# A change to a kernel

A Trainium2 kernel in raw Bass. Each change is traced through the code before it is run; then its result is given, and at the end why.

## The inputs

From the reference program:

~~~python
kernel_name = 'mk_gnn_preln_d4_gnn_r32_b95f37'
~~~

The reference program's inputs, by name, type and shape:

~~~text
x: float32 [3125, 256]
src: int32 [50000]
dst: int32 [50000]
edge_type_16: int32 [50000]
L0_gnn_W1: float32 [256, 256]
L0_gnn_b1: float32 [256]
L0_gnn_W2: float32 [256, 256]
L0_gnn_b2: float32 [256]
L0_gnn_a: float32 [1]
L1_gnn_relvectors: float32 [16, 256]
L1_gnn_w_ih: float32 [768, 256]
L1_gnn_w_hh: float32 [768, 256]
L1_gnn_b_ih: float32 [768]
L1_gnn_b_hh: float32 [768]
L2_gnn_W: float32 [256, 256]
L2_gnn_b: float32 [256]
L2_gnn_gamma: float32 [256]
L2_gnn_beta: float32 [256]
L3_gnn_weight: float32 [256, 256]
L3_gnn_attn_l: float32 [4, 64]
L3_gnn_attn_r: float32 [4, 64]
~~~

## The kernel

This version passes the check below. Parts that the changes do not touch are left out, as marked.

~~~python
import math
from collections import namedtuple
from contextlib import ExitStack
import concourse.bass as bass
from concourse import mybir
F32, BF16, F16 = mybir.dt.float32, mybir.dt.bfloat16, mybir.dt.float16
F8, I32, U32, U16 = mybir.dt.float8e4, mybir.dt.int32, mybir.dt.uint32, mybir.dt.uint16
ALU = mybir.AluOpType
ACT = mybir.ActivationFunctionType
AX = mybir.AxisListType
NODES, EDGES, FEAT, RELS, HEADS = 3125, 50000, 256, 16, 4
P = 125
TILES = NODES // P
CHUNKS = EDGES // P
PITCH = 128
ROW = TILES * PITCH
WORDS = PITCH // 4
WIN = 25
WPT = P // WIN
WINDOWS = NODES // WIN
KEYS = TILES * WIN
HALF_A = 13
QUAD, BULK = 4, 8
KW = 640
RELW = 160
HALVES = 314
EVEN, ODD = float(0x38), float(0x3800)
SLOT = 128
BATCH = 5
def capacities():
    out = []
    for n in range(WINDOWS):
        share = math.sqrt((n + 1) / WINDOWS) - math.sqrt(n / WINDOWS)
        mean = EDGES * share
        out.append(math.ceil((mean + 5 * math.sqrt(mean * (1 - share))) / SLOT))
    return out
CAP = capacities()
FIRST = [sum(CAP[:n]) for n in range(WINDOWS + 1)]
SLOTS = FIRST[WINDOWS]
GROUPS = -(-SLOTS // SLOT)
PADDED = EDGES + (max(CAP) + 1) * SLOT
# ... lines 42 to 74 left out
        self.eng, self.sem, self.per_tile, self.n = eng, sem, per_tile, 0
# ... lines 76 to 79 left out
    def link(self, ins):
        self.n += 1
        assert self.n <= self.per_tile
        ins.then_inc(self.sem, 1)
        self.eng.wait_ge(self.sem, self.base + self.n)
        return self
class Kernel:
    def __init__(self, nc, ctx, d):
# ... lines 88 to 93 left out
        self.adj_all = sb("adj", [128, TILES, ROW], F8)
        self.adj = self.adj_all[0:P, :, :]
# ... lines 96 to 163 left out
        quads = [self.big[:, QUAD * KW * n:QUAD * KW * (n + 1)] for n in range(2)] + [flat8[:, 0:QUAD * KW]]
        self.key_half, self.key_byte = (self.big[:, 2 * QUAD * KW + 4 * GROUPS * SLOT * n:2 * QUAD * KW + 4 * GROUPS * SLOT * (n + 1)]
                                        .bitcast(F32) for n in range(2))
        self.hot_keys = [q.rearrange("p (u n) -> p u n", u=QUAD) for q in quads]
# ... lines 168 to 170 left out
        at = 4 * QUAD * KW
        self.iota_keys = self.big[:, at:at + 2 * KW].bitcast(F16)
        self.iota_lo = self.big[:, at + 2 * KW:at + 2 * KW + 512].bitcast(F32)
        at = 4 * FEAT
        self.key_hi = self.work[:, at:at + GROUPS * SLOT]
        at += GROUPS * SLOT
        self.key_low = self.work[:, at:at + 3 * GROUPS * SLOT // 2].bitcast(F16).rearrange("p (k s) -> p k s", k=3)
        at += 3 * GROUPS * SLOT // 2
# ... lines 179 to 182 left out
    def sem(self, name):
        self.phase_sems.append(self.nc.alloc_semaphore(name=name))
        return self.phase_sems[-1]
# ... lines 186 to 197 left out
def edge_sums(k, name, x, key, other, value, outdegree=False):
# ... lines 199 to 209 left out
    with nc.Block() as block:
# ... lines 211 to 245 left out
        def _(dve):
            def run(general):
# ... lines 248 to 251 left out
                with dve.Fori(0, TILES) as i:
                    with dve.Fori(0, CHUNKS // DEEP) as h:
                        for slot in range(DEEP):
# ... lines 255 to 258 left out
                            v.tensor_scalar(oh[slot], iota[:, 0:P], keyf[slot], offset[:, bass.ds(i, 1)],
                                            ALU.subtract, ALU.is_equal).then_inc(hot, 1)
# ... lines 261 to 310 left out
def main(k, built):
# ... lines 312 to 316 left out
    slots = k.big[0:P, :].rearrange("p (t j c) -> p t j c", t=4, c=PITCH)
    cols = k.adj.rearrange("p j (t c) -> p j t c", c=PITCH)
# ... lines 319 to 339 left out
    D = sems("deg_", "plus_one root pads")
# ... lines 341 to 347 left out
    G = sems("gru_", "acc copied turned turned_out product rz read gates pre new x var rstd nmr h hi lo diagonal")
    hold_in = [k.sem(f"gru_hold{n}") for n in range(len(hold))]
    x_in = k.sems("cell_x_in")
    C = sems("gcn_", "acc copied product read var rstd x var2 rstd2 nmr2 h turned turned_out product_z z left")
# ... lines 352 to 357 left out
    flat = k.adj[:, :, :].rearrange("p t c -> p (t c)")
# ... lines 359 to 371 left out
    def sync(sp):
# ... lines 373 to 413 left out
        sp.wait_ge(built["used"], SLOTS)
# ... lines 415 to 462 left out
    def gpsimd(pool):
# ... lines 464 to 477 left out
        pool.wait_ge(built["used"], SLOTS)
        g.memset(slots[:, :, :, P:PITCH], 0.0).then_inc(D["pads"], 1)
        pool.wait_ge(D["plus_one"], 1)
        g.tensor_tensor(k.dinv[:, 0:TILES], k.dinv[:, 0:TILES], k.mhalf[:, 0:TILES], ALU.pow).then_inc(D["root"], 1)
# ... lines 482 to 495 left out
    def tensor(pe):
        def flip(f):
# ... lines 498 to 503 left out
            for j in range(j0, j1):
                last = pe.matmul(k.ps[0:P, f % 4, (j - j0) * P:(j - j0 + 1) * P], k.adj[:, i, PITCH * j:PITCH * j + P],
# ... lines 506 to 539 left out
        def mean2(i, j0, j1):
            if j0 == 0 and i >= 4:
                pe.wait_ge(M["t"], i - 3)
            for j in range(j0, j1):
                if i == 0 and j in (0, EARLY):
                    pe.wait_ge(A["lo"], EARLY if j == 0 else TILES)
                last = pe.matmul(k.ps[0:P, i % 4, :], k.adj[:, j, PITCH * i:PITCH * i + P], k.pairA[:, j, :],
# ... lines 547 to 581 left out
        def turn_hold(p):
# ... lines 583 to 590 left out
            last.then_inc(G["turned"], 1)
# ... lines 592 to 628 left out
        def turn_h(i):
# ... lines 630 to 635 left out
            last.then_inc(C["turned"], 1)
# ... lines 637 to 716 left out
        for n in range(BATCH):
# ... lines 718 to 720 left out
    def scalar(act):
# ... lines 722 to 773 left out
        def turned_out(p):
            act.wait_ge(G["turned"], p + 1)
# ... lines 776 to 799 left out
        def norm_x(i):
            act.wait_ge(C["nmr2"], i + 1)
            if i >= 2:
                act.wait_ge(C["turned"], i - 1)
            s.activation(k.ho[i % 2][:, :], k.x3[:, i, :], ACT.Relu, bias=k.st2[i % 2][:, 10:11],
                         scale=k.st2[i % 2][:, 9:10]).then_inc(C["h"], 1)
        def turned_h_out(i):
            act.wait_ge(C["turned"], i + 1)
# ... lines 808 to 886 left out
    def vector(dve):
        v = nc.vector
        stt = v.scalar_tensor_tensor
        own = Chain(dve, k.sem("main_own"), 100000).tile(0)
# ... lines 891 to 938 left out
        def overlay(i):
            own.link(v.tensor_tensor(k.over, k.over, k.adj[:, i, :].bitcast(U32), ALU.bitwise_or))
# ... lines 941 to 954 left out
        def low_m(i):
            dve.wait_ge(M["hi"], i + 1)
            v.tensor_tensor(k.pairB[:, i, FEAT:2 * FEAT], k.t[i % 2], k.pairB[:, i, 0:FEAT], ALU.subtract).then_inc(M["lo"], 1)
# ... lines 958 to 979 left out
        def low_h(i):
            dve.wait_ge(B["hi"], i + 1)
            stt(out=k.pairA[:, i, FEAT:2 * FEAT], in0=k.ho[i % 2][:, :], scalar=UP, in1=k.pairA[:, i, 0:FEAT],
                op0=ALU.mult, op1=ALU.subtract).then_inc(B["lo"], 1)
        def biases(i):
# ... lines 985 to 989 left out
            stt(out=k.adj[:, i, PITCH * i:PITCH * i + P], in0=k.ident[:, 0:P], scalar=1.0 / CNT, in1=k.adj[:, i, PITCH * i:PITCH * i + P],
# ... lines 991 to 1034 left out
        dve.wait_ge(D["root"], 1)
# ... lines 1036 to 1057 left out
                low_g(2 * p - 1)
            if p + 1 < NP:
                scale(p + 1)
        own.link(v.tensor_scalar(k.rsD4[:, 0:TILES], k.rsD[:, 0:TILES], UP / CNT, k.gunscale[:, :], ALU.mult, ALU.mult))
        after_g(TILES - 1)
        low_g(TILES - 1)
        dve.wait_ge(built["padded"], 1)
        dve.wait_ge(A["lo"], TILES)
        own.link(v.memset(k.over, 0))
        for i in range(TILES):
            overlay(i)
            combine(i)
            low_m(i)
            if i == 0:
                source_keys()
        ballot()
        skip_bias(0)
        for i in range(TILES):
            after_x(i)
            if i + 1 < TILES:
                skip_bias(i + 1)
            low_h(i)
        for i in range(TILES):
            biases(i)
            if i >= 1:
                cell(i - 1)
            reset(i)
            if i >= 1:
                low_s(i - 1)
        cell(TILES - 1)
        low_s(TILES - 1)
        for i in range(TILES):
            norm_c(i)
        for n, (t0, t1) in enumerate(SPREAD):
            dve.wait_ge(T["spread"], n + 1)
            v.tensor_scalar(equal[:, t0:t1, :], k.ps[0:P, 1 + n % 3, 0:P * (t1 - t0)].rearrange("p (t e) -> p t e", e=P), k.index[0:P, :],
                            None, ALU.is_equal).then_inc(T["equal"], 1)
        dve.wait_ge(T["numbers"], 1)
        here = mask.rearrange("p (e t) -> p e t", t=TILES)
        own.link(v.tensor_tensor(here, k.number[:, 0:TILES].unsqueeze(1).to_broadcast([P, TILES, TILES]),
                                   k.src_key[:, 0, :].unsqueeze(2).to_broadcast([P, TILES, TILES]), ALU.is_equal))
        for n in range(BATCH):
            tiles = slice(5 * n, 5 * n + 5)
            dve.wait_ge(T["found"], n + 1)
            own.link(v.tensor_tensor(picked.rearrange("p (e t h) -> p e t h", e=5, h=HEADS),
                                       k.ps[0:P, 1 + n, 0:500].rearrange("p (e t h) -> p e t h", e=5, h=HEADS),
                                       here[:, tiles, :].unsqueeze(3).to_broadcast([P, 5, TILES, HEADS]), ALU.mult))
            own.link(v.tensor_reduce(al[:, tiles, :], picked.rearrange("p (e t h) -> p e h t", e=5, h=HEADS), AX.X, ALU.add))
        verdict()
        for n, (t0, t1) in enumerate(PART):
            PT = t1 - t0
            a, f, x = al[:, t0:t1, :], far[:, t0:t1, :], k.x3[:, t0:t1, :]
            most = k.st[0][:, 0:PT]
            dve.wait_ge(gathered[n], 16 * PT)
            own.link(v.tensor_tensor(a, a, f[:, :, FEAT:FEAT + HEADS], ALU.add))
            own.link(stt(out=a, in0=a, scalar=0.01, in1=a, op0=ALU.mult, op1=ALU.max))
            own.link(v.tensor_reduce(most, a, AX.X, ALU.max))
            v.tensor_tensor(a, a, most.unsqueeze(2).to_broadcast([P, PT, HEADS]), ALU.subtract).then_inc(T["shifted"], 1)
            dve.wait_ge(T["raised"], n + 1)
            own.link(v.tensor_reduce(most, a, AX.X, ALU.add))
            own.link(v.reciprocal(most, most))
            own.link(v.tensor_tensor(a, a, most.unsqueeze(2).to_broadcast([P, PT, HEADS]), ALU.mult))
            own.link(v.tensor_tensor(near[:, 0:FEAT * PT].rearrange("p (t h c) -> p t h c", h=HEADS, c=DH),
                                       f[:, :, 0:FEAT].rearrange("p t (h c) -> p t h c", h=HEADS),
                                       a.unsqueeze(3).to_broadcast([P, PT, HEADS, DH]), ALU.mult))
            sums = total[:, 0:DH * PT].rearrange("p (t c) -> p t c", c=DH)
            own.link(v.tensor_reduce(sums, near[:, 0:FEAT * PT].rearrange("p (t h c) -> p t c h", h=HEADS, c=DH), AX.X, ALU.add))
            v.tensor_tensor(x.rearrange("p t (h c) -> p t h c", h=HEADS), x.rearrange("p t (h c) -> p t h c", h=HEADS),
                            sums.unsqueeze(2).to_broadcast([P, PT, HEADS, DH]), ALU.add).then_inc(T["done"], 1)
    return Stage(sync, gpsimd, vector, scalar, tensor)
def build(k):
    nc, d = k.nc, k.d
    last_in, row_in = k.sem("build_last_in"), nc.alloc_semaphore(name="build_row_in")
    x_in = [k.sem(f"build_x{n}") for n in range(BATCH)]
    small_in, rel_in, h_out = k.sem("build_small_in"), k.sem("build_rel_in"), k.sem("build_h_out")
    iotas, runs, padded = k.sem("build_iotas"), k.sem("build_runs"), k.sem("build_padded")
    first_known, start_known, placed, indexed = (k.sem("build_" + n) for n in ("first", "start", "placed", "indexed"))
    edges_in = [nc.alloc_semaphore(name=f"build_edges{g}") for g in range(GROUPS)]
    keyed, turned, key_out = k.sem("build_keyed"), k.sem("build_turned"), k.sem("build_key_out")
    var, rstd, nmr = k.sem("build_var"), k.sem("build_rstd"), k.sem("build_nmr")
# ... lines 1138 to 1143 stand in the diff
    def area(n, width):
        return temp[:, n * SG:n * SG + width]
    raw = temp[:, 0:3 * SG].bitcast(I32).rearrange("p (g e k) -> p g e k", g=GROUPS, k=3)
    raw_rows = temp[:, 0:3 * SG].bitcast(I32).rearrange("p (g n) -> p g n", g=GROUPS)
    tile, lo_key, rel_key, din, hi_key = (area(3 + n, SG).rearrange("p (g e) -> p g e", e=SLOT) for n in range(5))
    win_of, chosen, mark = area(8, SG), area(9, SG), area(10, SG)
    ends, near = area(11, CHUNKS).bitcast(I32), area(12, P).bitcast(I32)
    col = area(13, 64)
    pidx, thresh, count, count_i, near_count, before, at2 = (col[:, n:n + 1] for n in (0, 1, 2, 3, 4, 5, 6))
    rhs = col[:, 8:10]
    slot_at, slot_f, slot_i = col[:, 10:10 + GROUPS], col[:, 20:20 + GROUPS], col[:, 30:30 + GROUPS].bitcast(I32)
    where = col[:, 40:40 + 2 * GROUPS].rearrange("p (g k) -> p g k", k=2)
    stats = k.ln[:, 0:6 * TILES].rearrange("p (t k) -> p t k", k=6)
    moments = k.ln[:, 6 * TILES:8 * TILES].rearrange("p (t k) -> p t k", k=2)
    neg_mean, spread, dev, shift = (k.ln[:, n * TILES:(n + 1) * TILES] for n in (8, 9, 10, 11))
    per = TILES // BATCH
    def sync(sp):
        sp.dma_start(ends[0:P, :], d["dstT"][P - 1:P, :].rearrange("o c -> (o c)").partition_broadcast(P)).then_inc(last_in, 16)
        for n in range(BATCH):
            sp.dma_start(k.xall[:, per * n:per * (n + 1), :], d["x"][:, per * n:per * (n + 1), :]).then_inc(x_in[n], 16)
        sp.dma_start(k.rel[:, :], d["relv"][:, :]).then_inc(rel_in, 16)
        for n in range(BATCH):
            sp.wait_ge(h_ready, per * (n + 1))
            settle(sp, k)
            sp.dma_start(d["h0p"][:, per * n:per * (n + 1), :], k.xall[:, per * n:per * (n + 1), :]).then_inc(h_out, 16)
        sp.wait_ge(h_out, 16 * BATCH)
        sp.wait_ge(small_in, 48)
        sp.wait_ge(rel_in, 16)
    def gpsimd(pool):
        g = nc.gpsimd
        def iota(out, pattern, base, step):
            return g.iota(out, pattern=pattern, base=base, channel_multiplier=step, allow_small_or_imprecise_dtypes=True)
        def root(n):
            part = slice(per * n, per * (n + 1))
            pool.wait_ge(var, n + 1)
            g.tensor_tensor(dev[:, part], spread[:, part], k.mhalf[:, part], ALU.pow).then_inc(rstd, 1)
            pool.wait_ge(rstd, n + 1)
            g.tensor_tensor(shift[:, part], neg_mean[:, part], dev[:, part], ALU.mult).then_inc(nmr, 1)
        def gather(n):
            g.indirect_dma_start(raw_rows[:, n, :], None, d["edges"],
                                 bass.IndirectOffsetOnAxis(ap=slot_i[:, n:n + 1], axis=0)).then_inc(edges_in[n], 16)
        iota(thresh, [[0, 1]], 0, WIN)
        iota(pidx, [[0, 1]], 0, 1)
        iota(k.iota_lo, [[1, 128]], 0, 0).then_inc(iotas, 1)
        g.memset(k.mhalf[:, :], -0.5)
        n = 0
        while n < WINDOWS:
            same = 1
            while n + same < WINDOWS and CAP[n + same] == CAP[n]:
                same += 1
            iota(win_of[:, FIRST[n]:FIRST[n + same]], [[1, same], [0, CAP[n]]], n, 0)
            n += same
        g.memset(win_of[:, SLOTS:SG], float(2 * WINDOWS))
        iota(slot_at, [[SLOT * SLOT, GROUPS]], 0, SLOT).then_inc(runs, 1)
        pool.wait_ge(first_known, 1)
        g.indirect_dma_start(near[0:P, :], None, d["dst_rows"],
                             bass.IndirectOffsetOnAxis(ap=count_i[0:P, :].bitcast(I32), axis=0)).then_inc(row_in, 16)
        iota(k.iota_keys, [[1, KW]], 0, 0)
        g.memset(k.ones[:, :], 1.0).then_inc(runs, 1)
        root(0)
# ... lines 1204 to 1219 stand in the diff
        own = Chain(dve, ok, 1000).tile(0)
        def count_of(out, x, y, width):
            return v.tensor_scalar(mark[0:P, 0:width], x, y, 0.0, ALU.is_lt, ALU.add, accum_out=out)
        def moments_of(n):
            dve.wait_ge(x_in[n], 16)
            part = slice(per * n, per * (n + 1))
            for i in range(per * n, per * (n + 1)):
                last = v.bn_stats(stats[:, i, :], k.xall[:, i, :])
            own.link(last)
            for i in range(per * n, per * (n + 1)):
                last = v.bn_aggr(moments[:, i, :], stats[:, i, :])
            own.link(last)
            v.tensor_scalar(neg_mean[:, part], moments[:, part, 0], -1.0, None, ALU.mult)
            v.tensor_scalar(spread[:, part], moments[:, part, 1], EPS, 1.0 / UP ** 2, ALU.add, ALU.mult).then_inc(var, 1)
        def keys(a, b):
            for n in range(a, b):
                dve.wait_ge(edges_in[n], 16)
            g = slice(a, b)
            src, dst, rel = (raw[:, g, :, n] for n in range(3))
            base = where[:, g, 1:2].to_broadcast([128, b - a, SLOT])
            v.tensor_copy(rel_key[:, g, :], rel)
            own.link(v.tensor_tensor(din[:, g, :], dst, base, ALU.subtract))
            own.link(v.tensor_scalar(tile[:, g, :], src, 0.5, 1.0 / P, ALU.add, ALU.mult))
            own.link(v.tensor_scalar(tile[:, g, :], tile[:, g, :], -0.5, None, ALU.add))
            own.link(v.tensor_scalar(tile[:, g, :], tile[:, g, :], 12582912.0, None, ALU.add))
            own.link(v.tensor_scalar(tile[:, g, :], tile[:, g, :], -12582912.0, None, ALU.add))
            stt(out=lo_key[:, g, :], in0=tile[:, g, :], scalar=-float(P), in1=src, op0=ALU.mult, op1=ALU.add)
            stt(out=hi_key[:, g, :], in0=din[:, g, :], scalar=float(TILES), in1=tile[:, g, :], op0=ALU.mult,
                op1=ALU.add).then_inc(keyed, b - a)
        def magnitudes():
            scratch, mag = k.st[1], k.work[:, 0:2 * FEAT].rearrange("f (c n) -> f c n", c=KC)
            absb = k.t[0]
            dve.wait_ge(small_in, 48)
            dve.wait_ge(runs, 2)
            stt(out=mag, in0=k.W1[:, :, :], scalar=-1.0, in1=k.W1[:, :, :], op0=ALU.mult, op1=ALU.max).then_inc(abs_ready, 1)
            stt(out=absb, in0=k.b1[:, :], scalar=-1.0, in1=k.b1[:, :], op0=ALU.mult, op1=ALU.max)
            own.link(stt(out=scratch[:, 1:2], in0=k.slope[:, :], scalar=-1.0, in1=k.slope[:, :], op0=ALU.mult, op1=ALU.max))
            own.link(v.tensor_scalar(scratch[:, 1:2], scratch[:, 1:2], 1.0, None, ALU.max))
        def scales():
            scratch, absb = k.st[1], k.t[0]
            dve.wait_ge(bound, 1)
            own.link(stt(out=absb, in0=k.ps[0:P, 5, 0:FEAT], scalar=16.0, in1=absb, op0=ALU.mult, op1=ALU.add))
            own.link(v.tensor_reduce(scratch[:, 0:1], absb, AX.X, ALU.max))
            own.link(v.tensor_scalar(scratch[:, 0:1], scratch[:, 0:1], scratch[:, 1:2], None, ALU.mult))
            own.link(v.tensor_scalar(scratch[:, 0:1], scratch[:, 0:1], 2.0 ** -60, None, ALU.max))
            own.link(v.tensor_scalar(scratch[:, 2:3].bitcast(I32), scratch[:, 0:1].bitcast(I32), 0x7F800000, None,
                                     ALU.bitwise_and))
            own.link(v.tensor_scalar(scratch[:, 3:4], scratch[:, 2:3], 2.0 ** -14, None, ALU.mult))
            own.link(v.reciprocal(k.gscale[:, :], scratch[:, 3:4]))
            v.tensor_scalar(k.gunscale[:, :], scratch[:, 3:4], CNT, None, ALU.mult)
            own.link(v.tensor_tensor(k.gslope[:, :], k.gscale[:, :], k.slope[:, :], ALU.mult))
        def halves(a, b):
            dve.wait_ge(key_out, b)
            part = slice(SLOT * a, SLOT * b)
            hi, half, byte = k.key_hi[:, part], k.key_half[:, part], k.key_byte[:, part]
            own.link(v.tensor_scalar(half, hi, 0.5, -0.25, ALU.mult, ALU.add))
# ... lines 1276 to 1282 stand in the diff
            part = slice(BULK * m, BULK * (m + 1))
            v.tensor_tensor(k.hot_lo[m % 2], k.iota_keys[:, 0:128].unsqueeze(1).to_broadcast([128, BULK, 128]),
                            k.key_low[:, 0, part].unsqueeze(2).to_broadcast([128, BULK, 128]), ALU.is_equal)
            v.tensor_tensor(k.hot_rel[m % 2].rearrange("p u (a b) -> p u a b", b=32)[:, :, 0:5:4, 0:WIN],
                            k.iota_keys[:, 0:WIN].unsqueeze(1).unsqueeze(1).to_broadcast([128, BULK, 2, WIN]),
                            k.key_low[:, 1:3, part].rearrange("p k u -> p u k").unsqueeze(3).to_broadcast([128, BULK, 2, WIN]),
                            ALU.is_equal)
# ... lines 1290 to 1296 stand in the diff
            last.then_inc(hot, 1)
        def inverse_degree(i):
            dve.wait_ge(deg_in, i + 1)
            v.tensor_copy(k.indeg[:, i:i + 1], k.ps[0:P, 4 + i % 2, 256:257])
            own.link(v.tensor_scalar(k.rsB[:, i:i + 1], k.ps[0:P, 4 + i % 2, 256:257], 1.0, 1.0 / CNT, ALU.max, ALU.mult))
            v.reciprocal(k.rsB[:, i:i + 1], k.rsB[:, i:i + 1]).then_inc(deg_out, 1)
        def combine(i):
            dve.wait_ge(aw_out, i + 1)
            wait_past(dve, lo, i - 1)
            stt(out=k.t[i % 2], in0=k.ps[0:P, 6 + i % 2, FEAT:2 * FEAT], scalar=k.rsB[:, i:i + 1], in1=k.aw[i % 2],
                op0=ALU.mult, op1=ALU.add).then_inc(t_ready, 1)
        v.memset(k.rel_area.bitcast(U32), 0)
        v.memset(k.odeg8[:, :], 0.0)
        dve.wait_ge(iotas, 1)
        own.link(v.tensor_scalar(k.ident_all[:, :], k.iota_lo, pidx, None, ALU.is_equal))
        v.tensor_copy(k.identb[:, :], k.ident)
        dve.wait_ge(last_in, 16)
        own.link(count_of(count[0:P, :], ends[0:P, :], thresh[0:P, :], CHUNKS))
        own.link(v.tensor_scalar(count[0:P, :], count[0:P, :], float(CHUNKS - 1), None, ALU.min))
        v.tensor_copy(count_i[0:P, :].bitcast(I32), count[0:P, :]).then_inc(first_known, 1)
        dve.wait_ge(runs, 1)
        own.link(v.tensor_scalar(chosen[0:P, :], win_of[0:P, :], pidx[0:P, :], None, ALU.is_equal))
        own.link(count_of(before[0:P, :], win_of[0:P, :], pidx[0:P, :], SG))
        moments_of(0)
        dve.wait_ge(row_in, 16)
        v.tensor_copy(rhs[0:P, 1:2], thresh[0:P, :])
        own.link(count_of(near_count[0:P, :], near[0:P, :], thresh[0:P, :], P))
        own.link(stt(out=at2[0:P, :], in0=count[0:P, :], scalar=float(P), in1=near_count[0:P, :], op0=ALU.mult, op1=ALU.add))
        stt(out=rhs[0:P, 0:1], in0=before[0:P, :], scalar=-float(SLOT), in1=at2[0:P, :], op0=ALU.mult,
            op1=ALU.add).then_inc(start_known, 1)
        dve.wait_ge(placed, 1)
        own.link(v.tensor_copy(where, k.ps[:, 4, 0:2 * GROUPS].rearrange("p (g k) -> p g k", k=2)))
        own.link(v.tensor_tensor(slot_f, where[:, :, 0], slot_at, ALU.add))
        own.link(v.tensor_scalar(slot_f, slot_f, float(EDGES), 3.0, ALU.min, ALU.mult))
        v.tensor_copy(slot_i, slot_f).then_inc(indexed, 1)
        magnitudes()
        moments_of(1)
        scales()
        keys(0, 1)
        tile_done, b = [FIRST[WPT * (i + 1)] for i in range(TILES)], 0
        for q in range(-(-SLOTS // QUAD)):
            if q % 2 == 0:
                if q == 0:
                    halves(0, 1)
                if QUAD * q == SLOT:
                    halves(1, GROUPS)
                bulk(q // 2)
            quad(q)
            if q in (3, 6, 10):
                moments_of({3: 2, 6: 3, 10: 4}[q])
            if q == 8:
                keys(1, GROUPS)
            while b < TILES and tile_done[b] <= QUAD * (q + 1):
                if b >= 1:
                    inverse_degree(b - 1)
                if b >= 2:
                    combine(b - 2)
                b += 1
        combine(TILES - 2)
        inverse_degree(TILES - 1)
        combine(TILES - 1)
    def scalar(act):
        s = nc.scalar
        def h(n):
            act.wait_ge(nmr, n + 1)
            for i in range(per * n, per * (n + 1)):
                s.activation(k.xall[:, i, :], k.xall[:, i, :], ACT.Relu, bias=shift[:, i:i + 1],
                             scale=dev[:, i:i + 1]).then_inc(h_own, 1)
                act.wait_ge(h_own, i + 1)
                s.activation(k.pairA[:, i, 0:FEAT], k.xall[:, i, :], ACT.Copy).then_inc(h_ready, 1)
        def key_rows(g):
            act.wait_ge(turned, g + 1)
            ps = k.ps[:, 6 + g % 2, :].rearrange("p (k s) -> p k s", k=4)
            part = slice(SLOT * g, SLOT * (g + 1))
            s.copy(k.key_hi[:, part], ps[:, 0, :])
            s.copy(k.key_low[:, :, part], ps[:, 1:4, :]).then_inc(key_out, 1)
        def evict(n):
            b, q = n // WPT, n % WPT
            act.wait_ge(used, FIRST[n + 1])
            out = k.adj[:, :, PITCH * b + WIN * q:PITCH * b + WIN * (q + 1)]
            for a, (d0, d1) in enumerate(((0, HALF_A), (HALF_A, WIN))):
                last = s.activation(out[:, :, d0:d1], k.ps[0:P, 2 * (n % 2) + a, 0:(d1 - d0) * TILES]
                                    .rearrange("p (n j) -> p j n", j=TILES), ACT.Copy, scale=1.0 / CNT, saturate=False)
            last.then_inc(evicted, 1)
            if q == WPT - 1:
                s.copy(k.CT[:, b, :], k.ps[0:RELS, 4 + b % 2, 0:P]).then_inc(ct_out, 1)
        def scale_high(i):
            act.wait_ge(acc, i + 1)
            act.wait_ge(deg_out, i + 1)
            wait_past(act, t_ready, i - 1)
            s.activation(k.aw[i % 2], k.ps[0:P, 6 + i % 2, 0:FEAT], ACT.Copy, scale=k.rsB[:, i:i + 1]).then_inc(aw_out, 1)
        def split(i):
            if i == 0:
                act.wait_ge(h_low, TILES)
                act.wait_ge(h_out, 16 * BATCH)
            act.wait_ge(t_ready, i + 1)
            s.copy(k.pairB[:, i, 0:FEAT], k.t[i % 2]).then_inc(hi, 1)
        act.dma_start(k.W1[:, :, :], d["W1"].rearrange("(c f) n -> f c n", f=128)).then_inc(small_in, 16)
        act.dma_start(k.b1[:, :], d["b1"].partition_broadcast(P)).then_inc(small_in, 16)
        act.dma_start(k.slope[:, :], d["a"].partition_broadcast(P)).then_inc(small_in, 16)
        h(0)
        key_rows(0)
        h(1)
        h(2)
        for g in range(1, GROUPS):
            key_rows(g)
        for n in range(WINDOWS):
            b, q = n // WPT, n % WPT
            evict(n)
            if n < BATCH - 3:
                h(3 + n)
            if q == 0 and b >= 2:
                scale_high(b - 2)
            if q == 2 and b >= 3:
                split(b - 3)
        split(TILES - 3)
        scale_high(TILES - 2)
        split(TILES - 2)
        scale_high(TILES - 1)
        split(TILES - 1)
    def tensor(pe):
        def agg(i, j0, j1):
            if j0 == 0:
                pe.wait_ge(evicted, WPT * (i + 1))
                if i == 0:
                    pe.wait_ge(h_low, TILES)
                wait_past(pe, t_ready, i - 1)
            for j in range(j0, j1):
                last = pe.matmul(k.ps[0:P, 6 + i % 2, :], k.adj[:, j, PITCH * i:PITCH * i + P], k.pairA[:, j, :],
                                 start=(j == 0), stop=(j == TILES - 1))
            if j1 == TILES:
                last.then_inc(acc, 1)
        def in_degree(i):
            pe.wait_ge(ct_out, i + 1)
            pe.matmul(k.ps[0:P, 4 + i % 2, 256:257], k.CT[:, i, :], k.ones[0:RELS, 0:1], start=True,
                      stop=True).then_inc(deg_in, 1)
        def window(n):
            b, q = n // WPT, n % WPT
            wait_past(pe, evicted, n - 1)
            if q == 0:
                wait_past(pe, deg_out, b - 1)
            bank = 2 * (n % 2)
            for s in range(FIRST[n], FIRST[n + 1]):
                if s == 9 * QUAD:
                    for g in range(1, GROUPS):
# ... lines 1442 to 1447 stand in the diff
                for a, (d0, d1) in enumerate(((0, HALF_A), (HALF_A, WIN))):
                    pe.matmul(k.ps[0:128, bank + a, 0:(d1 - d0) * TILES], low, keys[:, d0 * TILES:d1 * TILES], start=start,
                              stop=True, skip_group_check=True)
                pe.matmul(k.ps[0:128, 4 + b % 2, WIN * q:WIN * (q + 1)], rel[:, 0:128], rel[:, 128:128 + WIN], start=start,
                          stop=True, skip_group_check=True).then_inc(used, 1)
        def turn_keys(g):
            pe.wait_ge(keyed, g + 1)
            wait_past(pe, key_out, g - 1)
            for n, x in enumerate((hi_key, lo_key, rel_key, din)):
                last = pe.transpose(k.ps[:, 6 + g % 2, SLOT * n:SLOT * (n + 1)], x[:, g, :], k.ident_all[:, :])
            last.then_inc(turned, 1)
        pe.wait_ge(start_known, 1)
        for g in range(GROUPS):
            last = pe.matmul(k.ps[:, 4, 2 * g:2 * (g + 1)], chosen[0:P, SLOT * g:SLOT * (g + 1)], rhs[0:P, :], start=True, stop=True)
        last.then_inc(placed, 1)
        pe.wait_ge(abs_ready, 1)
        mag = k.work[:, 0:2 * FEAT].rearrange("f (c n) -> f c n", c=KC)
        for c in range(KC):
            last = pe.matmul(k.ps[0:P, 5, 0:FEAT], k.ones[:, :], mag[:, c, :], start=(c == 0), stop=(c == KC - 1))
        last.then_inc(bound, 1)
        turn_keys(0)
        for n in range(WINDOWS):
            b, q = n // WPT, n % WPT
            window(n)
            if b >= 1:
                if q == 1:
                    in_degree(b - 1)
                    agg(b - 1, 0, 5)
                elif q >= 2:
                    agg(b - 1, *((5, 12), (12, 19), (19, 25))[q - 2])
        in_degree(TILES - 1)
        agg(TILES - 1, 0, TILES)
    return Stage(sync, gpsimd, vector, scalar, tensor), {"used": used, "evicted": evicted, "lo": lo, "padded": padded, "rel_in": rel_in,
                                                         "averaged": t_ready, "degrees": deg_out}
def restore(k):
    nc, d = k.nc, k.d
    loaded, fixed, halved, own, stored = (k.sem("restore_" + n) for n in ("loaded", "fixed", "halved", "own", "stored"))
    with nc.Block() as block:
        @block.sync
        def _(sp):
            sp.dma_start(k.W1[:, :, :], d["W1"].rearrange("(c f) n -> f c n", f=128)).then_inc(fixed, 16)
            sp.dma_start(k.rel[:, :], d["relv"][:, :]).then_inc(fixed, 16)
            for i in range(TILES):
                sp.wait_ge(stored, 16 * i)
                sp.dma_start(k.t[0], d["h0p"][:, i, :]).then_inc(loaded, 16)
                sp.wait_ge(halved, i + 1)
                sp.dma_start(rows(d["h0"], i), k.t[1]).then_inc(stored, 16)
            sp.wait_ge(stored, 16 * TILES)
            sp.wait_ge(fixed, 32)
        @block.vector
        def _(dve):
            v = nc.vector
            chain = Chain(dve, own, 1000).tile(0)
            chain.link(v.memset(k.adj[:, :, :].bitcast(U32), 0))
            for i in range(TILES):
                dve.wait_ge(loaded, 16 * (i + 1))
                chain.link(v.tensor_copy(k.pairA[:, i, 0:FEAT], k.t[0]))
                chain.link(v.tensor_tensor(k.pairA[:, i, FEAT:2 * FEAT], k.t[0], k.pairA[:, i, 0:FEAT], ALU.subtract))
                v.tensor_scalar(k.t[1], k.t[0], 1.0 / UP, None, ALU.mult).then_inc(halved, 1)
def relations(k):
    nc, d = k.nc, k.d
    DEEP = 4
    loaded = [k.sem(f"rel_indexed{m}") for m in range(DEEP)]
    made, hot, summed, out_ready, counted, ok = (k.sem("rel_" + n) for n in ("made", "hot", "summed", "out", "counted", "ok"))
    iota, offset, zero = k.work[0:P, 0:128], k.work[0:P, 128:160], k.work[0:P, 256:512]
    ends = [k.work[0:P, 160 + 2 * n:162 + 2 * n].bitcast(I32) for n in range(DEEP)]
    keyf = [k.work[0:P, 160 + 2 * DEEP + 2 * n:162 + 2 * DEEP + 2 * n] for n in range(DEEP)]
    oh = [k.work[0:P, 512 + 128 * n:512 + 128 * n + P] for n in range(DEEP)]
    rh = [k.work[0:P, 512 + 128 * (DEEP + n):512 + 128 * (DEEP + n) + RELS] for n in range(DEEP)]
    with nc.Block() as block:
        @block.sync
        def _(sp):
            def run(general):
                if not general:
                    return
                with sp.Fori(0, TILES) as i:
                    with sp.Fori(0, CHUNKS // DEEP) as h:
                        for slot in range(DEEP):
                            c = DEEP * h + slot
                            sp.wait_ge(summed, CHUNKS * i + c + 1)
# ... lines 1528 to 1542 left out
        def _(dve):
            def run(general):
# ... lines 1545 to 1548 left out
                with dve.Fori(0, TILES) as i:
                    with dve.Fori(0, CHUNKS // DEEP) as h:
                        for slot in range(DEEP):
# ... lines 1552 to 1555 left out
                            v.tensor_scalar(rh[slot], iota[:, 0:RELS], keyf[slot][:, 1:2], None, ALU.is_equal)
                            v.tensor_scalar(oh[slot], iota[:, 0:P], keyf[slot][:, 0:1], offset[:, bass.ds(i, 1)],
                                            ALU.subtract, ALU.is_equal).then_inc(hot, 1)
# ... lines 1559 to 1596 left out
def degrees(k):
    nc = k.nc
    have_b, root, ok = k.sem("deg2_have_b"), k.sem("deg2_root"), k.sem("deg2_ok")
    n = slice(0, TILES)
    with nc.Block() as block:
        @block.gpsimd
        def _(pool):
            nc.gpsimd.memset(k.big[0:P, 0:2 * ROW].bitcast(U32), 0)
            pool.wait_ge(have_b, 1)
            nc.gpsimd.tensor_tensor(k.dinv[:, n], k.dinv[:, n], k.mhalf[:, n], ALU.pow).then_inc(root, 1)
        @block.vector
        def _(dve):
            v = nc.vector
            v.tensor_scalar(k.dinv[:, n], k.indeg[:, n], 1.0, None, ALU.add).then_inc(have_b, 1)
            dve.wait_ge(root, 1)
# ... lines 1612 to 1708 left out
def aggregate(k, pe, par, half, src, extra_ready=None, columns=None):
    settle(pe, k)
    if columns is None:
        a = k.blk[par][:, :].rearrange("p (j c) -> p j c", c=PITCH)
    else:
        a = k.adj[:, :, PITCH * columns:PITCH * (columns + 1)]
# ... lines 1715 to 1740 left out
def scatter_mean(k, name, src, first):
    nc, d = k.nc, k.d
    S = {n: k.sem(f"{name}_{n}") for n in (
        "row", "flipped", "flip_a", "flip_v", "degree", "scale", "blk", "acc", "aw", "t", "turned", "tT", "product",
# ... lines 1745 to 1751 left out
    GROUPS = [(4 * g, min(4 * g + 4, TILES)) for g in range((TILES + 3) // 4)]
    with nc.Block() as block:
# ... lines 1754 to 1784 left out
        def _(pool):
            def copy_row(i, par, half):
                wait_past(pool, S["flipped"], len(GROUPS) * (i - 1))
                wait_past(pool, S["degree"], i - 1)
                nc.gpsimd.tensor_copy(k.row[par][:, :].bitcast(U32),
                                      k.adj[:, bass.ds(i, 1), :].bitcast(U32).rearrange("p o w -> p (o w)")
                                      ).then_inc(S["row"], 1)
            def root(i, par, half):
                inverse_deviation(k, pool, i, k.st[par], S["var"], S["rstd"], S["nmr"])
            pipelined(pool, [(0, copy_row)] if first else [(3, root)])
        @block.tensor
        def _(pe):
            def run(general):
                def flip(i, par, half):
                    pe.wait_ge(S["row"], i + 1)
                    row = k.row[par][:, :].rearrange("p (j c) -> p j c", c=PITCH)
                    for g, (j0, j1) in enumerate(GROUPS):
# ... lines 1802 to 1817 left out
                def turn_t(i, par, half):
                    pe.wait_ge(S["t"], i + 1)
                    wait_past(pe, S["tT"], i)
                    turn(k, pe, S, i, par, 2, 0, k.t[par], None).then_inc(S["turned"], 1)
# ... lines 1822 to 1828 left out
        def _(act):
            s = nc.scalar
            def flip_out(i, par, half):
                wait_past(act, S["acc"], i - 1)
                wait_slot(act, kept, par, half)
                blk = k.blk[par][:, :].rearrange("p (j c) -> p j c", c=PITCH)
                for g in (0, 2, 4, 6):
                    j0, j1 = GROUPS[g]
                    act.wait_ge(S["flipped"], len(GROUPS) * i + g + 1)
# ... lines 1838 to 1841 left out
            def degree(i, par, half):
# ... lines 1843 to 1845 left out
                row, out = (x[:, :].rearrange("p (j c) -> p j c", c=PITCH)[:, :, 0:P] for x in (k.row[par], k.junk))
# ... lines 1847 to 1860 left out
            def tT_out(i, par, half):
                act.wait_ge(S["turned"], i + 1)
# ... lines 1863 to 1880 left out
        def _(dve):
# ... lines 1882 to 1885 left out
            def flip_out(i, par, half):
                wait_past(dve, S["acc"], i - 1)
                wait_slot(dve, kept, par, half)
                blk = k.blk[par][:, :].rearrange("p (j c) -> p j c", c=PITCH)
                for g in (1, 3, 5):
                    j0, j1 = GROUPS[g]
                    dve.wait_ge(S["flipped"], len(GROUPS) * i + g + 1)
# ... lines 1893 to 1904 left out
            def combine(i, par, half):
                dve.wait_ge(S["aw"], i + 1)
                wait_past(dve, S["turned"], i - 1)
# ... lines 1908 to 1943 left out
            def low_h(i, par, half):
                dve.wait_ge(S["hi"], i + 1)
                stt(out=k.pairA[:, bass.ds(i, 1), FEAT:2 * FEAT], in0=k.ho[par][:, :].unsqueeze(1), scalar=UP,
                    in1=k.pairA[:, bass.ds(i, 1), 0:FEAT], op0=ALU.mult, op1=ALU.subtract).then_inc(S["lo"], 1)
            pipelined(dve, ([(0, flip_out), (0, scale)] if first else []) +
                      [(5, low_g if first else low_h), (agg_lag + 3, after_g if first else after_x),
# ... lines 1950 to 1955 left out
def gru(k):
    nc, d = k.nc, k.d
    S = {n: k.sem("gru_" + n) for n in ("acc", "aw", "t", "turned", "tT", "product", "u", "x", "hi",
# ... lines 1959 to 1965 left out
    with nc.Block() as block:
        @block.sync
        def _(sp):
            def load(i, par, half):
                wait_past(sp, S["turned"], i - 1)
# ... lines 1971 to 1989 left out
        def _(pool):
            def root(i, par, half):
                inverse_deviation(k, pool, i, k.st[par], S["var"], S["rstd"], S["nmr"], k.dinvu)
            pipelined(pool, [(5, root)])
        @block.tensor
        def _(pe):
            def run(general):
# ... lines 1997 to 1999 left out
                def turn_both(i, par, half):
# ... lines 2001 to 2008 left out
                    turn(k, pe, S, i, par, 2 + par, 2 * P, k.hin[par], None).then_inc(S["turned"], 1)
# ... lines 2010 to 2022 left out
        def _(act):
# ... lines 2024 to 2028 left out
            def tT_out(i, par, half):
                act.wait_ge(S["turned"], i + 1)
# ... lines 2031 to 2049 left out
        def _(dve):
# ... lines 2051 to 2053 left out
            def combine(i, par, half):
                dve.wait_ge(S["aw"], i + 1)
                wait_past(dve, S["turned"], i - 1)
# ... lines 2057 to 2083 left out
            def low(i, par, half):
# ... lines 2085 to 2087 left out
            pipelined(dve, [(7, low), (5, cell), (4, reset), (3, biases), (0, combine)])
# ... lines 2089 to 2106 left out
def gcn(k):
    nc, d = k.nc, k.d
    S = {n: k.sem("gcn_" + n) for n in ("acc", "aw", "t", "turned", "tT", "product", "u", "x", "y", "var", "rstd", "nmr", "h",
# ... lines 2110 to 2114 left out
    with nc.Block() as block:
# ... lines 2116 to 2142 left out
        def _(pe):
            def run(general):
# ... lines 2145 to 2147 left out
                def turn_t(i, par, half):
                    pe.wait_ge(S["t"], i + 1)
                    wait_past(pe, S["tT"], i)
                    turn(k, pe, S, i, par, 2, 0, k.t[par], None).then_inc(S["turned"], 1)
# ... lines 2152 to 2166 left out
        def _(act):
# ... lines 2168 to 2173 left out
            def tT_out(i, par, half):
                act.wait_ge(S["turned"], i + 1)
# ... lines 2176 to 2199 left out
        def _(dve):
# ... lines 2201 to 2203 left out
            def combine(i, par, half):
# ... lines 2205 to 2207 left out
                wait_past(dve, S["turned"], i - 1)
# ... lines 2209 to 2234 left out
def attention(k):
# ... lines 2236 to 2240 left out
    far = k.adj[:, :, :].rearrange("p t c -> p (t c)")[:, 0:4 * TILES * ZW].bitcast(F32).rearrange("p (t z) -> p t z", z=ZW)
    prod = k.adj[:, :, :].rearrange("p t c -> p (t c)")[:, 4 * TILES * ZW:4 * TILES * ZW + 4 * PT * FEAT].bitcast(F32)
# ... lines 2243 to 2381 left out
~~~

## The check

Each version is built for the chip and then run in the instruction-level simulator with its race detector on. The run must end, and the outputs must be finite and agree with the reference within bounds. A version can fail by a data race, a semaphore race, a deadlock, NaN or inf, wrong values, a read of memory that it has not written, or a refusal by the build. The simulator fills memory that was never written with NaN and refuses most reads of bytes that still belong to an earlier tile. The race detector takes semaphore waits and drains, with what follows from them, as order. Queue order serves between TensorE's matmuls and transposes, except in the row-tile case below; on another engine it does not order a compute instruction's write after an earlier compute instruction's read, whatever the distance. It also counts as data races, when nothing orders them, two engines on one PSUM bank and 32-partition quadrant, reads included; two matmuls from different row tiles of one tiling mode into one bank and quadrant; and two Pool instructions in which different Q7 cores both read or both write the same 16 partitions, the cores being counted from each operand's start partition. A wait on an engine's compute instruction covers its earlier compute instructions. Most reads of SBUF or PSUM bytes last written under another tensor's name are refused, padding included.

## Change 1, to the kernel above

~~~diff
--- before.py
+++ after.py
@@ -1138,6 +1138,7 @@
     h_own, h_ready, h_low = k.sem("build_h_own"), k.sem("build_h"), k.sem("build_h_low")
     abs_ready, bound, ok = k.sem("build_abs"), k.sem("build_bound"), k.sem("build_ok")
     hot, used, evicted, ct_out = (k.sem("build_" + n) for n in ("hot", "used", "evicted", "ct_out"))
+    halved, fourth = k.sem("build_halved"), k.sem("build_fourth")
     deg_in, deg_out, acc, aw_out, t_ready, hi, lo = (k.sem("build_" + n) for n in ("deg_in", "deg_out", "acc", "aw", "t", "hi", "lo"))
     temp = k.adj_all[:, :, :].rearrange("p t c -> p (t c)").bitcast(F32)
     SG = SLOT * GROUPS
@@ -1204,16 +1205,37 @@
         pool.wait_ge(indexed, 1)
         for n in range(GROUPS):
             gather(n)
-        for n in range(1, BATCH):
-            root(n)
-        for i in range(TILES):
+        root(1)
+        def fourth_of(q):
+            s = QUAD * q + QUAD - 1
+            if QUAD * q == 0:
+                pool.wait_ge(halved, 1)
+            if QUAD * q == SLOT:
+                pool.wait_ge(halved, GROUPS)
+            if q >= 3:
+                pool.wait_ge(used, QUAD * (q - 2))
+            g.tensor_scalar(k.hot_keys[q % 3][:, QUAD - 1, 0:HALVES * 2].bitcast(U16), k.iota_keys[:, 0:HALVES],
+                            k.key_half[:, s:s + 1], k.key_byte[:, s:s + 1], ALU.is_equal, ALU.mult).then_inc(fourth, 1)
+        def low_h(i):
             pool.wait_ge(h_ready, i + 1)
             g.tensor_tensor(k.pairA[:, i, FEAT:2 * FEAT], k.xall[:, i, :], k.pairA[:, i, 0:FEAT], ALU.subtract).then_inc(h_low, 1)
-        pool.wait_ge(turned, GROUPS)
-        g.memset(k.adj.rearrange("p j (t c) -> p j t c", c=PITCH)[:, :, :, P:PITCH], 0.0).then_inc(padded, 1)
-        for i in range(TILES):
+        def low_m(i):
             pool.wait_ge(hi, i + 1)
             g.tensor_tensor(k.pairB[:, i, FEAT:2 * FEAT], k.t[i % 2], k.pairB[:, i, 0:FEAT], ALU.subtract).then_inc(lo, 1)
+        tile_done, low = [FIRST[WPT * (i + 1)] for i in range(TILES)], 0
+        for q in range(-(-SLOTS // QUAD)):
+            fourth_of(q)
+            if q in (3, 6, 10):
+                root({3: 2, 6: 3, 10: 4}[q])
+            if q < TILES:
+                low_h(q)
+            if QUAD * q == SLOT:
+                g.memset(k.adj.rearrange("p j (t c) -> p j t c", c=PITCH)[:, :, :, P:PITCH], 0.0).then_inc(padded, 1)
+            while low + 3 < TILES and tile_done[low + 3] <= QUAD * q:
+                low_m(low)
+                low += 1
+        for i in range(low, TILES):
+            low_m(i)
     def vector(dve):
         v = nc.vector
         stt = v.scalar_tensor_tensor
@@ -1276,7 +1298,8 @@
             own.link(v.tensor_scalar(half, half, 12582912.0, None, ALU.add))
             own.link(v.tensor_scalar(half, half, -12582912.0, None, ALU.add))
             own.link(stt(out=byte, in0=half, scalar=-2.0, in1=hi, op0=ALU.mult, op1=ALU.add))
-            own.link(v.tensor_scalar(byte, byte, ODD - EVEN, EVEN, ALU.mult, ALU.add))
+            v.tensor_scalar(byte, byte, ODD - EVEN, EVEN, ALU.mult, ALU.add).then_inc(halved, b - a)
+            dve.wait_ge(halved, b)
         def bulk(m):
             if m >= 2:
                 dve.wait_ge(used, BULK * (m - 1))
@@ -1290,7 +1313,7 @@
         def quad(q):
             if q >= 3:
                 dve.wait_ge(used, QUAD * (q - 2))
-            for u in range(QUAD):
+            for u in range(QUAD - 1):
                 s = QUAD * q + u
                 last = v.tensor_scalar(k.hot_keys[q % 3][:, u, 0:HALVES * 2].bitcast(U16), k.iota_keys[:, 0:HALVES],
                                        k.key_half[:, s:s + 1], k.key_byte[:, s:s + 1], ALU.is_equal, ALU.mult)
@@ -1442,6 +1465,8 @@
                         turn_keys(g)
                 if s % QUAD == 0 or s == FIRST[n]:
                     pe.wait_ge(hot, s // QUAD + 1)
+                if s % QUAD == QUAD - 1:
+                    pe.wait_ge(fourth, s // QUAD + 1)
                 start = s == FIRST[n]
                 low, keys = k.hot_lo[s // BULK % 2][:, s % BULK, :], k.hot_keys[s // QUAD % 3][:, s % QUAD, :]
                 rel = k.hot_rel[s // BULK % 2][:, s % BULK, :]
~~~

### Trace

1. Hunks in order.
 - Semaphores `halved` and `fourth` are added.
 - Pool: the runs of roots, `h_low`, pad memset and `lo` become one loop over quads. New `fourth_of(q)` writes `hot_keys[q % 3][:, 3, 0:628]`. The wait on `turned` goes.
 - DVE: the last link of `halves` becomes an increment of `halved` by b - a with a wait.
 - `quad` writes three slots instead of four.
 - PE waits on `fourth` at s % 4 == 3.

2. Sizes from `capacities()`. For n = 0 the mean is 4472.1 and the margin 319.1, so 4791.2/128 gives 38. The next values are 17, 13, 11, 10, then 9, 9 (n = 6: 877.7 + 146.8 = 1024.5, just over 1024), 8, 8. After that come 7 for n = 9..11, 6 for 12..17, 5 for 18..29, 4 for 30..55 and 3 for 56..124. The sum is 89 + 18 + 16 + 21 + 36 + 60 + 104 + 207 = 551. So SLOTS = 551, GROUPS = 5, and there are 138 quads, q = 0..137. `tile_done` begins 89, 130, 162, 190 and ends 536, 551.

3. Is the new Pool operand form legal? It has fp16 input from SBUF, two fp32 `[P, 1]` scalars of one dtype, and a 2-byte output in SBUF. No PSUM is touched. The values 0x38 and 0x3800 are exact in fp32. It is the form DVE used, and nothing in the Trainium skill forbids it on GPSIMD.

4. Are its inputs visible? `iota_keys` is written by Pool itself, and same-queue order is not enough across a read. The iota is followed by `g.memset(k.ones...)` with `runs` reaching 2. DVE waits `runs, 2` in `magnitudes()`, before `halves(0, 1)` raises `halved`. Pool waits `halved, 1`, so the path exists. `key_half` is linked before `byte`, and `byte` carries the increment. At q = 32, `halved` must reach 1 + 4 = 5 on both sides. DVE's own reads are covered by `dve.wait_ge(halved, b)`.

5. Buffer reuse. At q = 3 Pool waits used >= 4, and slots 0..3 were the users of `hot_keys[0]`. At q = 50 it waits 192, covering slots 188..191 of q = 47. DVE writes u = 0..2 and Pool u = 3, which are disjoint. PE slot 3 waits fourth >= 1 and slot 547 waits fourth >= 137.

6. Could the interleaving deadlock early? root(1) needs var 2, from `moments_of(1)` before `keys(0, 1)`. root(2) sits after `fourth_of(3)`, which needs used 4; DVE supplies var 3 after quad(3). ACT blocks in h(2) until then, and key_rows(1) is only needed around slot 36. low_h(15) needs h(3), which follows evict(0) at used 38. That requires fourth 9, long issued. low_h(20) needs h(4) after evict(1), used 55, and root(4) was issued at q = 10. low_h(24) follows used 88. PE's wait `h_low, TILES` comes after window(6), at used 107. No cycle here.

7. Could `low_m` deadlock? low_m(0) is reached when 190 <= 4q, q = 48. It needs hi 1 from split(0), after evict(17), whose slots end before 190. PE can run through slot 194 with fourth 48, then needs fourth 49 at slot 195; fourth_of(48) is already issued before low_m(0). combine(i) needs low_m(i-2), reached at `tile_done[i+1]`, while DVE asks for it only near `tile_done[i+2]`, at least 15 slots later. In the tail, low_m(20) goes at q = 134 since 536 <= 536, and low_m(21..24) follow the loop. That chain closes too.

8. Does the pad memset lose its guard with `turned, GROUPS` removed? It runs at q = 32 after `halved` 5. `halves(1, 5)` waits `key_out` 5, and ACT raised that only after `turned` 5. PE's transposes and DVE's key reads in `temp` are therefore over. Evictions write columns below 125 only.

9. The tail of the quad loop. Quad 137 has s = 548, 549, 550 as real slots. `fourth_of(137)` uses s = 551, which is not below SLOTS. PE's loop ends at 550, and 550 % 4 = 2, so `pe.wait_ge(fourth, 138)` is never issued. In the old code this dummy fourth column carried the `hot` increment, so PE's last `used` covered it. Now `used` = 551 can be reached while Pool still writes `hot_keys[137 % 3]` = `hot_keys[2]`, which is `flat8[0:2560]`, and reads `key_half` and `key_byte` column 551 and `iota_keys`. Pool waited only for used 540.

10. Who takes `used` = SLOTS as permission? Main's Pool stream does: `pool.wait_ge(built["used"], SLOTS)`. Before it, low_m(24) waits hi 25, which follows t_ready 25, and combine(24) waited lo 23, so low_m(22) was finished. It comes after `fourth_of(137)`, so Pool is covered. ACT's split(24) and DVE's combine(24) give those engines the same cover.

11. The SP stream has no such cover. Its build part ends with `h_out`, `small_in` and `rel_in`, all unrelated to the last quad. Main then has `sp.wait_ge(built["used"], SLOTS)` and goes on to the left-out lines. On SP, a wait for all one-hot matmuls likely stands before overwriting bytes they or their builders use. If that DMA lands on `flat8` or the key bytes in `big`, nothing orders it after Pool's write or reads for slot 551. The target is not printed, so this part stays an inference.

12. Weighing. Values are unaffected because slot 551 feeds nothing, and deadlock, operand and visibility questions closed. The remaining fault is the unawaited `fourth_of(137)` against SP's transfer released by `used` 551. The detector judges by order, so timing would not hide it. The forecast is a data race, with a pass if the hidden SP target lies elsewhere.

Verdict before the run: it fails with a data race (chance of passing: 36 in 100).

### Result

The version passed the check. It also gave the right result on a Trainium2 chip.

## Why change 1 passed

A near version deadlocked:

~~~text
DeadlockException: Deadlock detected!
simulate(): machine quiescent with 76 timeline(s) still parked — deadlock:
  core 0 I-1653: parked on SemWait { wait: SyncWait { sync_type: semaphore, id: 136, ant_name: Some("build_used"), wait_mode: sem_ge_imm, wait_value: Some(4), wait_reg: None }, receive_overhead_ns: 7 }
  core 0 I-5479: parked on SemWait { wait: SyncWait { sync_type: semaphore, id: 128, ant_name: Some("build_nmr"), wait_mode: sem_ge_imm, wait_value: Some(3), wait_reg: None }, receive_overhead_ns: 8 }
[cut]
~~~

From that version to this one:

~~~diff
--- before.py
+++ after.py
@@ -1206,6 +1206,5 @@
         for n in range(GROUPS):
             gather(n)
-        for n in range(1, BATCH):
-            root(n)
+        root(1)
         def fourth_of(q):
             s = QUAD * q + QUAD - 1
@@ -1227,4 +1226,6 @@
         for q in range(-(-SLOTS // QUAD)):
             fourth_of(q)
+            if q in (3, 6, 10):
+                root({3: 2, 6: 3, 10: 4}[q])
             if q < TILES:
                 low_h(q)
~~~

The likeliest break was a cycle between DVE and Pool, because each fourth one-hot slot now comes from Pool.

PE needs `fourth` 1 at slot 3. DVE's `quad(3)` waits for `used` 4, and `moments_of(2)`, which raises `var` to 3, runs only after `quad(3)`.

The near version ran `root(1)` to `root(4)` before any `fourth_of`. Pool would then stop in `root(2)` on `var` 3, with `fourth` still 0. PE stops at slot 3 and DVE stops on `build_used` 4. The message shows that last wait, and also `build_nmr` 3, which fits ACT in `h(2)`. The Pool and PE waits are inferred, since the message is cut.

Here, of `root(1)` to `root(4)`, only `root(1)` precedes the loop; its `var` 2 comes from `moments_of(1)`, before any quad. `root({3: 2, 6: 3, 10: 4}[q])` follows `fourth_of(3)`, `fourth_of(6)` and `fourth_of(10)`, matching DVE's `if q in (3, 6, 10):`. By `root(2)` Pool has issued four `fourth_of`, so DVE can pass `quad(3)`.

The rule comes from the code: an in-order engine must not wait for a value whose producer needs that engine's later instruction. The old kernel could run all roots first because DVE made all four slots.

The trace in hindsight. Step 6 closed the real risk with the right facts: `root(2)` after `fourth_of(3)`, `var` 3 after `quad(3)`. It omitted that `quad(3)` itself needs `used` 4, hence `fourth` 1.

Steps 11 and 12 went wrong. Step 9 is right that PE never waits for `fourth` 138 and that slot 551 feeds nothing. From `sp.wait_ge(built["used"], SLOTS)`, step 11 then assumed that SP's next transfer touches `flat8` or the key bytes without another wait. No printed line gives such a transfer, and the run with the race detector reports none. What keeps SP apart is not printed. The printed code supported only the weaker statement that Pool, ACT and DVE are covered, as step 10 found through `lo` 23, `t_ready` 25 and `hi` 25. A conflict needs two named accesses, and only one was shown; ranking it above the closed printed paths was the error.

The recount confirms 551 slots, 138 quads and 107 slots through window 6.

To carry over. When part of a loop's production moves to another in-order engine, check each wait placed ahead of that new work: its producer must not depend on moved work that comes later than the wait on that engine. Do not forecast a race until both accesses are identified.
